# A change to a kernel

A Trainium2 kernel in raw Bass. Each change is traced through the code before it is run; then its result is given, and at the end why.

## The inputs

From the reference program:

~~~python
kernel_name = 'mk_adaln_d1_jaxref_r2_5b31fd'
~~~

The reference program's inputs, by name, type and shape:

~~~text
L0_attn_x: float32 [4, 2048, 512]
L0_attn_Wq: float32 [512, 512]
L0_attn_bq: float32 [512]
L0_attn_Wk: float32 [512, 512]
L0_attn_bk: float32 [512]
L0_attn_Wv: float32 [512, 512]
L0_attn_bv: float32 [512]
L0_attn_Wo: float32 [512, 512]
L0_attn_bo: float32 [512]
L0_ffn_w_gate: float32 [1408, 512]
L0_ffn_w_up: float32 [1408, 512]
L0_ffn_w_down: float32 [512, 1408]
L0_c: float32 [4, 512]
L0_wmod: float32 [512, 3072]
~~~

## The kernel

This version passes the check below. Parts that the changes do not touch are left out, as marked.

~~~python
from contextlib import ExitStack
import concourse.bass as bass
from concourse import mybir
ALU = mybir.AluOpType
ACT = mybir.ActivationFunctionType
AX = mybir.AxisListType
F32 = mybir.dt.float32
F16 = mybir.dt.float16
I32 = mybir.dt.int32
U32 = mybir.dt.uint32
P = 128
B, L, D = 4, 2048, 512
H, HD = 16, 32
BH = B * H
TOP = L // 5
NQ = TOP + TOP % 2
QT = -(-NQ // P)
# ... lines 18 to 20 left out
KC = D // P
FC = FF // P
TB = 4
N = TB * P
TILES = L // P
NT = B * TILES
KROWS = 3 * HD
# ... lines 28 to 41 left out
def need(eng, sem, value):
    if isinstance(value, int) and value <= 0:
        return
    eng.wait_ge(sem, value)
# ... lines 46 to 52 left out
class Memory:
    def __init__(self, nc, stack):
        self.nc, self.stack, self.used = nc, stack, []
    def sb(self, name, shape, dtype):
        return self.stack.enter_context(self.nc.sbuf_tensor(name, shape, dtype))
    def ps(self, name, shape):
        return self.stack.enter_context(self.nc.psum_tensor(name, shape, F32))
    def sem(self, name):
        self.used.append(self.nc.alloc_semaphore(name))
        return self.used[-1]
    def sems(self, name, n):
        return [self.sem(f"{name}{k}") for k in range(n)]
# ... lines 65 to 67 left out
def queries(nc, keep, io, scratch, con, proj, h_hi, h_lo):
    BLOCKS = B * L // N
    PER_B = L // N
    PROJ_IN = {2: 1, 6: 2, 9: 3}
    PROJ_AT = {5: 1, 8: 2, 11: 3}
    with ExitStack() as stack:
# ... lines 74 to 80 stand in the diff
        mv = m.sb("mv", [P, TB, 2], F32)
        rstd = m.sb("rstd", [P, TB], F32)
# ... lines 83 to 91 left out
        mm = [m.ps(f"q_mm{k}", [P, D]) for k in range(4)]
        nps = m.ps("nps", [P, N])
        pst = m.ps("p0_modT", [P, D])
# ... lines 95 to 97 left out
        c_silu, mod_ready, mod_done = keep.sem("c_silu"), keep.sem("mod_ready"), keep.sem("mod_done")
        modT_ready, modT_done = keep.sem("modT_ready"), keep.sem("modT_done")
# ... lines 100 to 112 left out
        with nc.Block() as block:
# ... lines 114 to 158 left out
            def _(pool):
                pool.memset(con["ident"][:, :], 0.0).then_inc(ident_done, 1)
                pool.wait_ge(ident_done, 1)
                pool.affine_select(out=con["ident"][:, :], in_=con["ident"][:, :], compare_op=ALU.not_equal, fill=1.0,
                                   base=0, pattern=[[-1, P]], channel_multiplier=1).then_inc(consts_ready, 1)
                pool.memset(half[:, :], -0.5).then_inc(half_set, 1)
                pool.wait_ge(half_set, 1)
                def inverse_deviation(n):
# ... lines 167 to 172 left out
                    pool.tensor_tensor(shift[:, :], mv[:, :, 0], rstd[:, :], ALU.mult).then_inc(var_eps, 1)
                    pool.wait_ge(var_eps, n * 3 + 3)
                    pool.tensor_scalar(shift[:, :], shift[:, :], -1.0, None, ALU.mult).then_inc(rstd_done, 1)
                def low_of_h(n):
                    for k in range(2):
                        half_of = slice(k * KC // 2, (k + 1) * KC // 2)
                        pool.wait_ge(hhi_done, n * 2 + k + 1)
# ... lines 180 to 187 stand in the diff
                    if n + 1 < BLOCKS:
                        low_of_h(n + 1)
            @block.vector
            def _(ve):
                def moments(n):
                    ve.wait_ge(x_loaded[n % 3], n // 3 * 16 + 16)
                    need(ve, mv_done, n)
                    for t in range(TB):
                        last = ve.bn_stats(stats[:, t, :], xt[n % 3][:, t, :])
                    last.then_inc(stats_done, 1)
                    ve.wait_ge(stats_done, n + 1)
                    need(ve, rstd_done, n)
                    for t in range(TB):
                        last = ve.bn_aggr(mv[:, t, :], stats[:, t, :])
                    last.then_inc(mv_done, 1)
                def low_of_weights(k):
                    ve.wait_ge(proj_hi, k + 1)
                    ve.scalar_tensor_tensor(out=proj[k][1][:, :, :], in0=wt[k % 2][:, :, :], scalar=W_UP,
                                            in1=proj[k][0][:, :, :], op0=ALU.mult, op1=ALU.subtract).then_inc(proj_lo, 1)
# ... lines 207 to 213 left out
                def norms(n):
                    ve.wait_ge(sq_done, n + 1)
                    need(ve, nrm_turned, n)
                    ve.tensor_reduce(nrm[:, :], sq[:, :, :].rearrange("p t (h r) -> p (t h) r", r=HD), AX.X,
                                     ALU.add).then_inc(nrm_done, 1)
                ve.wait_ge(consts_ready, 1)
                ve.tensor_copy(con["ident16"][:, :], con["ident"][:, :])
# ... lines 221 to 234 stand in the diff
                        moments(n + 2)
# ... lines 236 to 245 left out
            def _(act):
# ... lines 247 to 249 left out
                def center(n):
                    act.wait_ge(rstd_done, n + 1)
                    for t in range(TB):
                        last = act.activation(xt[n % 3][:, t, :], xt[n % 3][:, t, :], ACT.Identity, bias=shift[:, t:t + 1],
                                              scale=rstd[:, t:t + 1])
                    last.then_inc(xhat_done, 1)
# ... lines 256 to 274 left out
                def take_norms(n):
                    act.wait_ge(nrm_turned, n + 1)
                    need(act, nrm_stored, n * 16)
                    act.activation(nrmT[:, :], nps[0:H, :], ACT.Copy).then_inc(nrmT_done, 1)
                act.wait_ge(c_loaded, 16)
# ... lines 280 to 288 stand in the diff
                    if n >= 1:
# ... lines 290 to 302 left out
            def _(pe):
                def turn(n, chunks):
                    pe.wait_ge(xhat_done, n + 1)
                    for c in chunks:
                        need(pe, h_done, n * KC + c - 1)
                        for t in range(TB):
                            last = pe.transpose(tp[c % 2][:, t * P:(t + 1) * P], xt[n % 3][:, t, c * P:(c + 1) * P],
                                                con["ident"][:, :])
                        last.then_inc(h_turned, 1)
# ... lines 312 to 317 left out
                def query(n, t):
                    if t == 0:
                        pe.wait_ge(hlo_done, n * 2 + 2)
                    need(pe, q_done, n * TB - TB + t + 1)
                    for k in range(KC):
                        hi, lo = (s[n % 2][:, k, t * P:(t + 1) * P] for s in (h_hi, h_lo))
                        pe.matmul(mm[t][:, :], hi, wq_hi[:, k, :], start=k == 0, stop=False)
                        pe.matmul(mm[t][:, :], hi, wq_lo[:, k, :], start=False, stop=False)
                        last = pe.matmul(mm[t][:, :], lo, wq_hi[:, k, :], start=False, stop=k == KC - 1)
                    last.then_inc(q_ready, 1)
# ... lines 328 to 378 stand in the diff
    UNIT_IN = {2 * 8 + k - 1 if k else 1: k for k in range(UNITS)}
    with ExitStack() as stack:
# ... lines 381 to 384 left out
        v32 = m.sb("v32", [P, H, TB, VCOLS], F32)
        zeros = m.sb("zeros", [P, D], F32)
# ... lines 387 to 396 stand in the diff
        f_mg = m.sb("f_magic", [P, FF], F32)
        f_quant = m.sb("f_quant", [P, FF], F32)
        f_hi, f_lo = ([m.sb(f"f_{k}", [P, FC, P], F16),
                       spare[:, FF + at:FF + at + FF // 2].bitcast(F16).rearrange("p (c n) -> p c n", n=P)]
                      for k, at in (("hi", 0), ("lo", FF // 2)))
# ... lines 402 to 427 stand in the diff
        g_ps = [m.ps(f"g_ps{k}", [P, N]) for k in range(2)]
        bias_loaded, ones_set, zeros_set = keep.sem("bias_loaded"), keep.sem("ones_set"), keep.sem("zeros_set")
        h_in = keep.sems("h_in", 2)
# ... lines 431 to 433 left out
        wmod_in, mod2_ready, mod2_step, mod2_done, mod_stored = (
            keep.sems("wmod_in", 2), keep.sem("mod2_ready"), keep.sem("mod2_step"), keep.sem("mod2_done"), keep.sem("mod_stored"))
# ... lines 436 to 442 left out
        rows_set, list_step, marked = keep.sem("l_rows_set"), keep.sem("l_step"), keep.sem("l_marked")
        summed, taken, list_moved, list_in, list_turned = (keep.sem("l_summed"), keep.sem("l_taken"), keep.sem("l_moved"),
                                                           keep.sem("l_in"), keep.sem("l_turned"))
        (wk_hi, wk_lo), (wv_hi, wv_lo) = proj[1:3]
        o_blocks = scratch["o"].rearrange("b (j t p) d -> (b j) p t d", t=TB, p=P)
# ... lines 448 to 469 left out
        def last_unit(s, g):
            return UNIT_IN.get((s * GROUPS + g) // KC - 1)
        with nc.Block() as block:
            @block.sync
            def _(sp):
# ... lines 475 to 502 left out
                def store_keys(s):
                    b, j = divmod(ORDER[s], PER_B)
                    sp.wait_ge(klo_done, s + 1)
                    for part, t in ((0, k_hi), (1, k_lo)):
                        sp.dma_start(scratch["k"][part, b].rearrange("(c p) l -> p c l", p=P)[:, :, j * N:(j + 1) * N],
                                     t[:, :, :]).then_inc(k_stored, 16)
# ... lines 509 to 523 left out
                for k in range(2):
                    at = 2 * (k + 1) * D
                    sp.dma_start(work[k][:, :].rearrange("p (k n) -> p k n", k=KC),
                                 io["wmod"].rearrange("(k p) n -> p k n", p=P)[:, :, at:at + 2 * D]).then_inc(wmod_in[k], 16)
                sp.wait_ge(zeros_set, 1)
# ... lines 529 to 557 stand in the diff
            def _(pool):
                pool.iota(row_i[:, :, :], pattern=[[P, TILES], [0, QH]], base=0, channel_multiplier=1).then_inc(rows_set, 1)
# ... lines 560 to 562 left out
                def scale_unit(i):
                    n = columns(i)
                    pool.wait_ge(f_read, i + 1)
                    pool.tensor_tensor(blocks(f_quant[:, 0:n]), blocks(f_quant[:, 0:n]), per_block(f_scale[:, 0:n // BLK], n // BLK),
                                       ALU.mult).then_inc(f_done, 1)
                for s in range(BLOCKS):
                    if unit_at(s, 0) is not None:
                        scale_unit(unit_at(s, 0))
                    pool.wait_ge(khi_done, s + 1)
# ... lines 572 to 577 stand in the diff
                    n = columns(i)
                    nb = n // BLK
                    src, mg = f_src[i % 2][:, 0:n], f_mg[:, 0:n]
# ... lines 581 to 604 left out
                def low_of_unit(i, k):
                    if k < len(banks_of(i)):
                        c0, n = banks_of(i)[k]
                        ve.wait_ge(fhi_done, banks_before(i) + k + 1)
                        ve.scalar_tensor_tensor(out=f_lo[i % 2][:, c0:c0 + n, :],
                                                in0=bank_of(i, k)[:, 0:n * P].rearrange("p (c n) -> p c n", n=P),
                                                scalar=F_UP, in1=f_hi[i % 2][:, c0:c0 + n, :], op0=ALU.mult,
                                                op1=ALU.subtract).then_inc(flo_done, 1)
                def take_values(s, t):
                    if t == 0:
                        need(ve, v_stored, s * 16)
# ... lines 616 to 640 stand in the diff
                    ve.wait_ge(settled, k + 1)
                    ve.tensor_scalar(trial[:, :], best[:, :], 1 << (BITS - 1 - k), None, ALU.bitwise_or).then_inc(tried, 1)
                    ve.wait_ge(tried, k + 1)
                    ve.tensor_scalar(a[:, :], nrm[:, :], trial[:, :].bitcast(F32), None, ALU.is_ge, ALU.add,
                                     accum_out=count[:, :]).then_inc(counted, 1)
# ... lines 646 to 650 left out
                def rank(g):
# ... lines 652 to 671 left out
                    elif g == 6:
# ... lines 673 to 676 left out
                        ve.tensor_scalar(e[:, :], r[:, :], -1.0, None, ALU.add).then_inc(slot_done, 1)
                def codes():
                    for k in range(2):
                        ve.wait_ge(slot_turned, k + 1)
                        turned = g_ps[k][:, :].rearrange("p (t s h) -> p s t h", s=2, h=BH)
                        ve.tensor_copy(slotT[:, :, :].rearrange("p (s k t) h -> p s k t h", s=2, k=2)[:, :, k, :, :], turned)\
                          .then_inc(list_step, 1)
# ... lines 684 to 690 stand in the diff
                    ve.wait_ge(list_step, 6)
                    ve.tensor_scalar(low_i[:, :, :], low_i[:, :, :], LOW - 1, None, ALU.bitwise_and).then_inc(list_step, 1)
# ... lines 693 to 717 stand in the diff
                ve.memset(zeros[:, :], 0.0).then_inc(zeros_set, 1)
# ... lines 719 to 721 left out
                    ve.tensor_tensor(pair[:, k * BH:(k + 1) * BH], con["ident"][:, 0:BH], con["ident"][:, BH:P], ALU.add)\
                      .then_inc(pairs_set, 1)
                ve.memset(shift[:, 0:BH], 0.0).then_inc(pairs_set, 1)
                ve.tensor_copy(shift[:, BH:P], con["ident"][:, 0:BH]).then_inc(pairs_set, 1)
                ve.wait_ge(pairs_set, 5)
                ve.wait_ge(bias_loaded, 32)
                for s in range(BLOCKS):
                    for g in range(GROUPS):
# ... lines 730 to 732 left out
                            count_trial(k)
# ... lines 734 to 755 stand in the diff
                def high_of_unit(i, k):
                    if k < len(banks_of(i)):
                        c0, n = banks_of(i)[k]
                        act.wait_ge(f_turned, banks_before(i) + k + 1)
                        if k == 0 and i >= 2:
                            act.wait_ge(f_stored[i % 2], 16 * stores_through(i - 2))
# ... lines 762 to 771 stand in the diff
                        at = s * GROUPS + g
# ... lines 773 to 778 left out
                        if g == KC:
# ... lines 780 to 789 stand in the diff
                    for k in range(KC):
# ... lines 791 to 806 left out
                def turn_unit(i, k):
                    if k < len(banks_of(i)):
                        c0, n = banks_of(i)[k]
                        if k == 0:
                            pe.wait_ge(f_done, i + 1)
                            if i == 1:
                                pe.wait_ge(taken, PARTS)
# ... lines 814 to 817 left out
                        for c in range(n):
# ... lines 819 to 832 stand in the diff
                        pe.wait_ge(pairs_set, 5)
                    pe.wait_ge(counted, k + 1)
                    pe.matmul(c_ps[:, 0:1], pair[:, :], count[:, :], start=True, stop=True).then_inc(summed_up, 1)
                def offsets(g):
# ... lines 837 to 843 left out
                    elif g == 7:
                        pe.wait_ge(slot_done, 1)
                        for k in range(2):
                            for t in range(4):
                                at = (k * 4 + t) * P
# ... lines 849 to 867 stand in the diff
                for s in range(BLOCKS):
                    for g in range(GROUPS):
                        at = s * GROUPS + g
                        if g < KC:
# ... lines 872 to 890 stand in the diff
    FULL = 2 * (QT - 1)
    CH = FULL + 1
    HALF = L // 2
# ... lines 894 to 900 left out
# ... lines 901 to 908 stand in the diff
        q_max = [m.sb(f"q_max{u}", [KROWS, NQ], F16) for u in range(2)]
        q_exp = [m.sb(f"q_exp{u}", [KROWS + 2, NQ], F16) for u in range(2)]
# ... lines 911 to 914 left out
        zeros = m.sb("o_zeros", [P, D], F32)
# ... lines 916 to 926 left out
# ... lines 927 to 935 stand in the diff
# ... lines 936 to 938 left out
        o_done, o_turned, o_step, o_divided = (keep.sem("o_done"), keep.sem("o_turned"), keep.sem("o_step"),
# ... lines 940 to 946 stand in the diff
        k_d = [scratch["k"][part].rearrange("b (h r) l -> (b h) r l", r=HD) for part in range(2)]
        def rows_of(t, total=NQ):
            return min(P, total - t * P)
# ... lines 950 to 961 left out
        with nc.Block() as block:
# ... lines 963 to 1001 left out
            def in_turn(i, u, d):
# ... lines 1003 to 1005 left out
# ... lines 1006 to 1031 stand in the diff
                    if h % H == 0:
                        pool.wait_ge(o_zeroed, 16 * (L // N) * (h // H + 1))
                    for t in range(QT):
# ... lines 1035 to 1046 stand in the diff
                    scatter(h)
                for u in range(2):
                    pool.wait_ge(o_stored[u], 16 * QT * BH // 2)
            @block.vector
            def _(ve):
                ve.memset(k_exp[0][KROWS:KROWS + 2, :], 1.0).then_inc(kmax_ones, 1)
# ... lines 1053 to 1057 left out
                ident = con["ident"][:, :].rearrange("p (j r) -> p j r", r=HD)
                ve.tensor_reduce(group[:, :], ident, AX.X, ALU.add).then_inc(groups_set, 1)
                ve.tensor_reduce(same_row[:, :], con["ident"][:, :].rearrange("p (j r) -> p r j", r=HD), AX.X, ALU.add)\
# ... lines 1061 to 1328 left out
        TB = 4
# ... lines 1330 to 1438 left out
                def moments(t, t4):
                    ve.wait_ge(x2_done, t + 1)
                    ve.bn_stats(stats[:, :], x2[t4 % 4][:, :]).then_inc(fst_done, 1)
                    hold(ve, fst_done, t + 1, ve_held)
                    ve.bn_aggr(mv[:, :], stats[:, :]).then_inc(fmv_done, 1)
# ... lines 1444 to 1532 left out
                def modulate(t, b):
                    hold(pool, fmv_done, t + 1, pool_held)
                    pool.tensor_scalar(rstd[:, :], mv[:, 1:2], EPS, None, ALU.add).then_inc(fve_done, 1)
                    pool.wait_ge(fve_done, t + 1)
                    pool.tensor_tensor(rstd[:, :], rstd[:, :], half[:, :], ALU.pow).then_inc(frs_done, 1)
                    hold(pool, fxh_done, t + 1, pool_held)
                    pool.tensor_tensor(h[:, :], h[:, :], vec["cb"][:, b, :], ALU.mult).then_inc(cb_done, 1)
                    hold(pool, cb_done, t + 1, pool_held)
                    pool.tensor_tensor(h[:, :], h[:, :], vec["sb"][:, b, :], ALU.add).then_inc(h2_done, 1)
# ... lines 1542 to 1702 left out
def build(nc, io):
    with ExitStack() as top:
        keep = Memory(nc, top)
        def dram(name, shape, dtype):
            return nc.dram_tensor(name, shape, dtype, kind="Internal").ap()
        scratch = {
# ... lines 1709 to 1711 left out
            "q": dram("q_d", [B, L, D], F32),
            "k": dram("k_d", [2, B, D, L], F16),
# ... lines 1714 to 1720 stand in the diff
            "ident": keep.sb("ident", [P, P], F32),
            "ident16": keep.sb("ident16", [P, P], F16),
            "p_bias": keep.sb("p_bias", [P, 1], F32),
            "modT": keep.sb("modT", [P, 2, KC, B], F32),
            "c_silu": keep.sb("c_silu", [P, KC, B], F32),
            "chosen": keep.sb("chosen", [P, QT, BH], U32),
            "o_zeroed": keep.sem("o_zeroed"),
            "f_in": keep.sem("f_in"),
# ... lines 1729 to 1746 stand in the diff
        "w_up": "L0_ffn_w_up", "w_down": "L0_ffn_w_down", "cT": "L0_c", "wmod": "L0_wmod"}
_TURNED = ("wqT", "wkT", "wvT", "woT", "cT")
def kernel(**inputs):
# ... lines 1750 to 1754 left out
    arrays, io = {}, {}
# ... lines 1756 to 1763 left out
        io[name] = nc.dram_tensor(f"in_{name}", a.shape, _mybir.dt.from_np(a.dtype), kind="ExternalInput").ap()
# ... lines 1765 to 1768 left out
~~~

## The check

Each version is built for the chip and then run in the instruction-level simulator with its race detector on. The run must end, and the outputs must be finite and agree with the reference within bounds. A version can fail by a data race, a semaphore race, a deadlock, NaN or inf, wrong values, a read of memory that it has not written, or a refusal by the build. The simulator fills memory that was never written with NaN and refuses most reads of bytes that still belong to an earlier tile.

## Change 1, to the kernel above

~~~diff
--- before.py
+++ after.py
@@ -74,7 +74,7 @@
         m = Memory(nc, stack)
         cT = m.sb("cT", [P, KC, B], F32)
         wmod = m.sb("wmod", [P, KC, 2 * D], F32)
-        mods = m.sb("mods", [B, 2, D], F32)
+        mods = m.sb("mods", [32 + B, D], F32)
         wt = [m.sb(f"wt{u}", [P, KC, D], F32) for u in range(2)]
         xt = [m.sb(f"x{u}", [P, TB, D], F32) for u in range(3)]
         stats = m.sb("stats", [P, TB, 6], F32)
@@ -180,8 +180,8 @@
                         pool.tensor_tensor(h_lo[n % 2][:, half_of, :], h32[:, half_of, :], h_hi[n % 2][:, half_of, :],
                                            ALU.subtract).then_inc(hlo_done, 1)
                 inverse_deviation(0)
+                low_of_h(0)
                 inverse_deviation(1)
-                low_of_h(0)
                 for n in range(BLOCKS):
                     if n + 2 < BLOCKS:
                         inverse_deviation(n + 2)
@@ -221,14 +221,13 @@
                 ve.memset(con["p_bias"][:, :], P_LOG_UP)
                 moments(0)
                 ve.wait_ge(mod_ready, 1)
-                ve.tensor_copy(mods[:, 0, :], mm[0][0:B, :]).then_inc(mod_done, 1)
-                moments(1)
-                ve.wait_ge(mod_ready, 2)
-                ve.tensor_scalar(mods[:, 1, :], mm[1][0:B, :], 1.0, None, ALU.add).then_inc(mod_done, 1)
-                low_of_weights(0)
+                ve.tensor_copy(mods[0:B, :], mm[0][0:B, :]).then_inc(mod_done, 1)
+                ve.tensor_scalar(mods[32:32 + B, :], mm[1][32:32 + B, :], 1.0, None, ALU.add).then_inc(mod_done, 1)
                 ve.wait_ge(modT_ready, 1)
                 ve.tensor_copy(con["modT"][:, :, :, :], pst[:, 0:2 * KC * B].rearrange("p (s k b) -> p s k b", s=2, k=KC))\
                   .then_inc(modT_done, 1)
+                low_of_weights(0)
+                moments(1)
                 ve.wait_ge(bq_loaded, 16)
                 for n in range(BLOCKS):
                     if n + 2 < BLOCKS:
@@ -280,9 +279,9 @@
                 act.activation(con["c_silu"][:, :, :], cT[:, :, :], ACT.Silu).then_inc(c_silu, 1)
                 center(0)
                 high_of_weights(0)
-                center(1)
                 act.wait_ge(modT_done, 1)
                 modulate(0, range(KC))
+                center(1)
                 for n in range(BLOCKS):
                     if n + 1 < BLOCKS:
                         modulate(n + 1, range(0, 2))
@@ -328,51 +327,80 @@
                 pe.wait_ge(c_silu, 1)
                 for k in range(2):
                     pe.wait_ge(wmod_loaded[k], 16)
-                    for c in range(KC):
-                        last = pe.matmul(mm[k][0:B, :], con["c_silu"][:, c, :], wmod[:, c, k * D:(k + 1) * D],
+                for c in range(KC):
+                    for k in range(2):
+                        last = pe.matmul(mm[k][32 * k:32 * k + B, :], con["c_silu"][:, c, :], wmod[:, c, k * D:(k + 1) * D],
                                          start=c == 0, stop=c == KC - 1)
-                    last.then_inc(mod_ready, 1)
+                last.then_inc(mod_ready, 1)
                 pe.wait_ge(consts_ready, 1)
+                turn(0, range(0, 2))
                 pe.wait_ge(mod_done, 2)
                 for s in range(2):
+                    lanes = slice(32 * s, 32 * s + B)
                     for c in range(KC):
                         at = (s * KC + c) * B
-                        last = pe.transpose(pst[:, at:at + B], mods[:, s, c * P:(c + 1) * P], con["ident"][0:B, 0:B])
+                        last = pe.transpose(pst[:, at:at + B], mods[lanes, c * P:(c + 1) * P], con["ident"][lanes, lanes])
                 last.then_inc(modT_ready, 1)
-                turn(0, range(KC))
+                turn(0, range(2, KC))
                 pe.wait_ge(proj_lo, 1)
                 for n in range(BLOCKS):
-                    if n + 1 < BLOCKS:
-                        turn(n + 1, range(0, 2))
-                    query(n, 0)
-                    if n + 1 < BLOCKS:
-                        turn(n + 1, range(2, KC))
-                    query(n, 1)
+                    if n == 0:
+                        query(0, 0)
+                        turn(1, range(0, 2))
+                        query(0, 1)
+                        turn(1, range(2, KC))
+                    else:
+                        if n + 1 < BLOCKS:
+                            turn(n + 1, range(0, 2))
+                        query(n, 0)
+                        if n + 1 < BLOCKS:
+                            turn(n + 1, range(2, KC))
+                        query(n, 1)
                     if n >= 2:
                         turn_norms(n - 2)
                     query(n, 2)
                     query(n, 3)
                 for n in (BLOCKS - 2, BLOCKS - 1):
                     turn_norms(n)
-def keys_values(nc, keep, io, scratch, con, proj, h_hi, h_lo):
+def queries_of(t):
+    return min(P, NQ - t * P)
+def fetch_queries(pool, scratch, con, early, h):
+    q_rows = scratch["q"].rearrange("b l (h r) -> (b l h) r", r=HD)
+    u = h % 2
+    need(pool, early["q_cut"], h - 1)
+    for t in range(QT):
+        n = queries_of(t)
+        pool.indirect_dma_start(early["q_sel"][u][0:n, t, :], None, q_rows,
+                                bass.IndirectOffsetOnAxis(ap=con["chosen"][0:n, t, h:h + 1], axis=0))\
+            .then_inc(early["q_in"][u], 16)
+def cut_queries(pool, early, h):
+    u = h % 2
+    sel, split = early["q_sel"][u], early["q_split"][u]
+    pool.wait_ge(early["q_in"][u], (h // 2 + 1) * 16 * QT)
+    need(pool, early["q_turned"], h - 1)
+    pool.tensor_copy(split[:, :, 0:2 * HD].rearrange("p t (k r) -> p t k r", k=2),
+                     sel[:, :, :].unsqueeze(2).to_broadcast([P, QT, 2, HD])).then_inc(early["q_high"], 1)
+    pool.wait_ge(early["q_high"], h + 1)
+    pool.tensor_tensor(split[:, :, 2 * HD:3 * HD], sel[:, :, :], split[:, :, 0:HD], ALU.subtract).then_inc(early["q_cut"], 1)
+def keys_values(nc, keep, io, scratch, con, proj, h_hi, h_lo, early):
     BLOCKS = B * L // N
     PER_B = L // N
     ORDER = [BLOCKS - 2, BLOCKS - 1] + list(range(BLOCKS - 2))
     GROUPS = 2 * KC
     BITS = 31
     W = L // 2
-    LOW = 64
+    LOW = 32
+    LOW_BITS = 5
     HIGH = -(-NQ // LOW)
-    QUARTERS = 4
-    QH = BH // QUARTERS
-    HALF = LOW // 2
-    PARTS = 2 * QUARTERS
+    PARTS = 8
+    QH = BH // PARTS
+    SLOTS = HIGH * LOW
     CHOOSE = GROUPS
-    MODS_AT = {GROUPS + 1: 2, GROUPS + 3: 3, 2 * GROUPS + 1: 4, 2 * GROUPS + 3: 5}
+    MODS = 2 * GROUPS + 1
     RANK = 5 * GROUPS
     MARK = 6 * GROUPS + 1
     SUM = MARK + 2
-    LIST = 8 * GROUPS + 3
+    LIST = SUM + 2 * PARTS + 5
     GATE_UNITS = FF // P
     UNITS = GATE_UNITS + B
     F_STEPS = 7
@@ -387,10 +415,10 @@
         spare = m.sb("t_spare", [P, 3 * W], F32)
         bv = m.sb("bv", [P, D], F32)
         bk = m.sb("bk", [P, KC], F32)
-        mods = m.sb("mods2", [B, 4, D], F32)
-        sgn = m.sb("sgn", [B, D], F32)
-        mag = m.sb("mag", [B, D], F32)
-        raw = m.sb("raw", [B, D], F32)
+        mods = m.sb("mods2", [P, D], F32)
+        sgn = m.sb("sgn", [P, D], F32)
+        mag = m.sb("mag", [P, D], F32)
+        raw = m.sb("raw", [P, D], F32)
         work = [m.sb(f"work{u}", [P, 2 * KC * D], F32) for u in range(2)]
         f_src = [m.sb("f_src", [P, FF], F32), spare[:, 0:FF]]
         f_amax, f_scale, f_inv = (m.sb(f"f_{k}", [P, FF // BLK], F32) for k in ("amax", "scale", "inv"))
@@ -402,26 +430,26 @@
         nrm, a, e = (spare[:, k * W:(k + 1) * W] for k in range(3))
         r = m.sb("t_r", [P, W], F32)
         ones = m.sb("t_ones", [P, W], F32)
-        pair = m.sb("t_pair", [P, P], F32)
+        pair = m.sb("t_pair", [P, P], F16)
         shift = m.sb("t_shift", [P, P], F32)
         best = m.sb("t_best", [P, 1], I32)
         trial = m.sb("t_trial", [P, 1], I32)
-        count = m.sb("t_count", [P, 1], F32)
+        count = m.sb("t_count", [P, 1], F16)
         enough = m.sb("t_enough", [P, 1], I32)
         left = m.sb("t_left", [P, 1], F32)
         slotT = m.sb("l_slotT", [P, TILES, BH], F32)
         high_i = m.sb("l_high_i", [P, TILES, BH], I32)
         low_i = m.sb("l_low_i", [P, TILES, BH], I32)
-        high = m.sb("l_high", [P, QUARTERS, TILES, QH], F16)
-        low = m.sb("l_low", [P, QUARTERS, TILES, QH], F16)
+        high = m.sb("l_high", [P, PARTS, TILES, QH], F16)
+        low = m.sb("l_low", [P, PARTS, TILES, QH], F16)
         row_i = m.sb("l_row_i", [P, TILES, QH], I32)
         row = m.sb("l_row", [P, TILES, QH], F16)
         base_i = m.sb("l_base_i", [P, BH], I32)
         base = m.sb("l_base", [P, BH], F32)
         row_at = [m.sb(f"l_row_at{u}", [P, TILES, HIGH, QH], F16) for u in range(2)]
-        low_at = [w[:, :].bitcast(F16).rearrange("p (c t h) -> p c t h", c=HALF, t=TILES) for w in work]
-        blocks_of = m.sb("l_blocks", [HIGH * QH, QUARTERS, QH, LOW], F16)
-        lists = m.sb("l_lists", [BH, HIGH * LOW], F16)
+        low_at = [w[:, 0:LOW * TILES * QH // 2].bitcast(F16).rearrange("p (c t h) -> p c t h", c=LOW, t=TILES) for w in work]
+        blocks_of = m.sb("l_blocks", [HIGH * QH, PARTS, QH, LOW], F16)
+        lists = m.sb("l_lists", [BH, SLOTS], F16)
         mm = [m.ps(f"mm{k}", [P, D]) for k in range(4)]
         f_ps = m.ps("f_ps", [P, N])
         c_ps = m.ps("c_ps", [P, N])
@@ -529,29 +557,30 @@
                 for s in range(BLOCKS):
                     next_unit(s, 0)
                     done_unit(s, 0)
-                    if s == 7:
+                    if s == 6:
                         load_unit(1)
                     next_unit(s, KC)
-                    if 8 <= s < 8 + PER_B:
-                        sp.dma_start(o_blocks[s - 8], zeros[:, :].unsqueeze(1).to_broadcast([P, TB, D]))\
+                    if 1 <= s < 1 + PER_B:
+                        sp.dma_start(o_blocks[s - 1], zeros[:, :].unsqueeze(1).to_broadcast([P, TB, D]))\
                           .then_inc(con["o_zeroed"], 16)
-                    store_keys(s)
-                    if s == 3:
-                        sp.wait_ge(mod2_done, 4)
-                        sp.dma_start(scratch["mod"][:, 2:6, :], mods[:, :, :]).then_inc(mod_stored, 16)
-                    if s * GROUPS < SUM + PARTS <= (s + 1) * GROUPS:
+                    if s * GROUPS < SUM + 2 * PARTS <= (s + 1) * GROUPS:
                         sp.wait_ge(taken, PARTS)
                         for h in range(QH):
                             sp.dma_start(list_blocks[h], blocks_of[h:HIGH * QH:QH, :, h, :]).then_inc(list_moved, 16)
                         sp.wait_ge(list_moved, 16 * QH)
                         sp.dma_start(lists[:, :], scratch["list"]).then_inc(list_in, 16)
+                    store_keys(s)
+                    if s == 3:
+                        sp.wait_ge(mod2_done, 4)
+                        for n in range(4):
+                            sp.dma_start(scratch["mod"][:, 2 + n, :], mods[32 * n:32 * n + B, :]).then_inc(mod_stored, 16)
                     done_unit(s, KC)
                     if s + 2 < BLOCKS:
                         load_h(s + 2)
                     store_values(s)
                 sp.wait_ge(k_stored, 32 * BLOCKS)
                 sp.wait_ge(v_stored, 16 * BLOCKS)
-                sp.wait_ge(mod_stored, 16)
+                sp.wait_ge(mod_stored, 16 * 4)
                 for u in range(2):
                     sp.wait_ge(f_stored[u], 16 * stores_through(UNITS - 1 - (UNITS - 1 - u) % 2))
             @block.gpsimd
@@ -572,6 +601,15 @@
                     pool.tensor_tensor(k_lo[:, :, :], k32[:, :, :], k_hi[:, :, :], ALU.subtract).then_inc(klo_done, 1)
                     if unit_at(s, KC) is not None:
                         scale_unit(unit_at(s, KC))
+                    if s * GROUPS < LIST + 2 * GROUPS <= (s + 1) * GROUPS:
+                        for u in range(2):
+                            pool.memset(early["q_sel"][u][:, :, :], 0.0).then_inc(early["q_zero"], 1)
+                        pool.wait_ge(early["q_zero"], 2)
+                        pool.wait_ge(early["listed"], 2)
+                        for u in range(2):
+                            fetch_queries(pool, scratch, con, early, u)
+                        for u in range(2):
+                            cut_queries(pool, early, u)
             @block.vector
             def _(ve):
                 def quantise(i, step):
@@ -616,25 +654,26 @@
                     ve.wait_ge(v_ready, s * TB + t + 1)
                     ve.scalar_tensor_tensor(out=v32[:, :, t, 0:HD], in0=heads_of(mm[t][:, :]), scalar=1.0 / W_UP,
                                             in1=heads_of(bv[:, :]), op0=ALU.mult, op1=ALU.add).then_inc(v_done, 1)
-                def take_mod(k):
-                    n = k - 2
-                    ve.wait_ge(mod2_ready, n + 1)
-                    src = g_ps[n % 2][0:B, :]
-                    if k == 3:
-                        ve.tensor_copy(mods[:, n, :], src).then_inc(mod2_done, 1)
-                    elif k == 4:
-                        ve.tensor_scalar(mods[:, n, :], src, 1.0, None, ALU.add).then_inc(mod2_done, 1)
+                def take_mod(n):
+                    if n == 0:
+                        ve.wait_ge(mod2_ready, 1)
+                    lanes = slice(32 * n, 32 * n + B)
+                    src, out = g_ps[0][lanes, :], mods[lanes, :]
+                    if n == 1:
+                        ve.tensor_copy(out, src).then_inc(mod2_done, 1)
+                    elif n == 2:
+                        ve.tensor_scalar(out, src, 1.0, None, ALU.add).then_inc(mod2_done, 1)
                     else:
                         at = 4 * (n // 3)
-                        ve.tensor_scalar(sgn[:, :], src, 0.0, 0.5, ALU.is_ge, ALU.subtract).then_inc(mod2_step, 1)
-                        ve.tensor_copy(raw[:, :], src).then_inc(mod2_step, 1)
+                        ve.tensor_scalar(sgn[lanes, :], src, 0.0, 0.5, ALU.is_ge, ALU.subtract).then_inc(mod2_step, 1)
+                        ve.tensor_copy(raw[lanes, :], src).then_inc(mod2_step, 1)
                         ve.wait_ge(mod2_step, at + 2)
-                        ve.scalar_tensor_tensor(out=mag[:, :], in0=raw[:, :], scalar=-1.0, in1=raw[:, :], op0=ALU.mult,
-                                                op1=ALU.max).then_inc(mod2_step, 1)
+                        ve.scalar_tensor_tensor(out=mag[lanes, :], in0=raw[lanes, :], scalar=-1.0, in1=raw[lanes, :],
+                                                op0=ALU.mult, op1=ALU.max).then_inc(mod2_step, 1)
                         ve.wait_ge(mod2_step, at + 3)
-                        ve.tensor_scalar(mag[:, :], mag[:, :], 0.25, 2.0, ALU.max, ALU.mult).then_inc(mod2_step, 1)
+                        ve.tensor_scalar(mag[lanes, :], mag[lanes, :], 0.25, 2.0, ALU.max, ALU.mult).then_inc(mod2_step, 1)
                         ve.wait_ge(mod2_step, at + 4)
-                        ve.tensor_tensor(mods[:, n, :], sgn[:, :], mag[:, :], ALU.mult).then_inc(mod2_done, 1)
+                        ve.tensor_tensor(out, sgn[lanes, :], mag[lanes, :], ALU.mult).then_inc(mod2_done, 1)
                 def count_trial(k):
                     if k == 0:
                         ve.wait_ge(nrm_loaded, 32)
@@ -684,7 +723,7 @@
                     ve.wait_ge(list_step, 2)
                     ve.tensor_copy(low_i[:, :, :], slotT[:, :, :]).then_inc(list_step, 1)
                     ve.wait_ge(list_step, 3)
-                    ve.tensor_scalar(high_i[:, :, :], low_i[:, :, :], 6, None, ALU.arith_shift_right).then_inc(list_step, 1)
+                    ve.tensor_scalar(high_i[:, :, :], low_i[:, :, :], LOW_BITS, None, ALU.arith_shift_right).then_inc(list_step, 1)
                     ve.wait_ge(rows_set, 1 + B)
                     ve.tensor_copy(row[:, :, :], row_i[:, :, :]).then_inc(list_step, 1)
                     ve.tensor_copy(base[:, :], base_i[:, :]).then_inc(list_step, 1)
@@ -693,25 +732,25 @@
                     ve.wait_ge(list_step, 7)
                     for part, whole in ((high, high_i), (low, low_i)):
                         ve.tensor_copy(part[:, :, :, :].rearrange("p q t h -> p t q h"),
-                                       whole[:, :, :].rearrange("p t (q h) -> p t q h", q=QUARTERS)).then_inc(list_step, 1)
+                                       whole[:, :, :].rearrange("p t (q h) -> p t q h", q=PARTS)).then_inc(list_step, 1)
                     ve.wait_ge(list_step, 9)
-                def mark(p):
-                    q, s = divmod(p, 2)
-                    need(ve, summed, p - 1)
-                    if s == 0:
+                def mark(p, step):
+                    if step == 0:
+                        need(ve, summed, p - 1)
                         for c in range(HIGH):
-                            ve.scalar_tensor_tensor(out=row_at[q % 2][:, :, c, :], in0=high[:, q, :, :], scalar=float(c),
+                            ve.scalar_tensor_tensor(out=row_at[p % 2][:, :, c, :], in0=high[:, p, :, :], scalar=float(c),
                                                     in1=row[:, :, :], op0=ALU.is_equal, op1=ALU.mult)
-                    for c in range(HALF):
-                        made = ve.tensor_scalar(low_at[p % 2][:, c, :, :], low[:, q, :, :], float(s * HALF + c), None, ALU.is_equal)
-                    made.then_inc(marked, 1)
+                    else:
+                        for c in range(LOW):
+                            made = ve.tensor_scalar(low_at[p % 2][:, c, :, :], low[:, p, :, :], float(c), None, ALU.is_equal)
+                        made.then_inc(marked, 1)
                 def rows_of_tokens():
                     ve.wait_ge(list_turned, 1)
                     turned = c_ps[:, 0:QT * BH].rearrange("p (t h) -> p t h", h=BH)
                     ve.scalar_tensor_tensor(out=con["chosen"][:, 0:QT - 1, :], in0=turned[:, 0:QT - 1, :], scalar=float(H),
-                                            in1=base[:, :].unsqueeze(1).to_broadcast([P, QT - 1, BH]), op0=ALU.mult, op1=ALU.add)
+                                            in1=base[:, :].unsqueeze(1).to_broadcast([P, QT - 1, BH]), op0=ALU.mult, op1=ALU.add).then_inc(early["listed"], 1)
                     ve.scalar_tensor_tensor(out=con["chosen"][0:LOW, QT - 1, :], in0=turned[0:LOW, QT - 1, :], scalar=float(H),
-                                            in1=base[0:LOW, :], op0=ALU.mult, op1=ALU.add)
+                                            in1=base[0:LOW, :], op0=ALU.mult, op1=ALU.add).then_inc(early["listed"], 1)
                 ve.memset(v32[:, :, :, HD:VCOLS], 1.0).then_inc(ones_set, 1)
                 ve.wait_ge(ones_set, 1)
                 ve.sem_inc(v_done, TB)
@@ -734,22 +773,24 @@
                         if unit_at(s, g) is not None:
                             for step in (2 * (g % KC), 2 * (g % KC) + 1):
                                 quantise(unit_at(s, g), step)
-                        if g % KC and last_unit(s, g) is not None:
-                            low_of_unit(last_unit(s, g), g % KC - 1)
-                        if at - 1 in MODS_AT:
-                            take_mod(MODS_AT[at - 1])
+                        if g % KC >= 2 and last_unit(s, g) is not None:
+                            low_of_unit(last_unit(s, g), g % KC - 2)
+                        if 0 < at - MODS <= 4:
+                            take_mod(at - MODS - 1)
                         if g > KC:
                             take_values(s, g - KC - 1)
                         if 0 <= at - RANK < GROUPS:
                             rank(at - RANK)
                         if at == MARK - 1:
                             codes()
-                        if 0 <= at - MARK < PARTS:
-                            mark(at - MARK)
+                        if 0 <= at - MARK < 2 * PARTS:
+                            mark(*divmod(at - MARK, 2))
                         if at == LIST + 1:
                             rows_of_tokens()
                         if 0 <= k < BITS:
                             keep_trial(k)
+                        if g % KC == KC - 1 and last_unit(s, g) is not None:
+                            low_of_unit(last_unit(s, g), 2)
                     take_values(s, TB - 1)
             @block.scalar
             def _(act):
@@ -762,10 +803,9 @@
                         act.activation(f_hi[i % 2][:, c0:c0 + n, :], bank_of(i, k)[:, 0:n * P].rearrange("p (c n) -> p c n", n=P),
                                        ACT.Copy, scale=F_UP).then_inc(fhi_done, 1)
                 def take_sums(p):
-                    q, s = divmod(p, 2)
                     act.wait_ge(summed, p + 1)
-                    act.activation(blocks_of[:, q, :, s * HALF:(s + 1) * HALF],
-                                   g_ps[p % 2][0:HIGH * QH, :].rearrange("p (l h) -> p h l", h=QH), ACT.Copy).then_inc(taken, 1)
+                    act.activation(blocks_of[:, p, :, :], g_ps[p % 2][0:HIGH * QH, 0:LOW * QH].rearrange("p (l h) -> p h l", h=QH),
+                                   ACT.Copy).then_inc(taken, 1)
                 act.wait_ge(bias_loaded, 32)
                 for s in range(BLOCKS):
                     for g in range(GROUPS):
@@ -780,10 +820,10 @@
                             act.wait_ge(k_done, s * KC + KC)
                             need(act, k_stored, s * 32)
                             act.activation(k_hi[:, :, :], k32[:, :, :], ACT.Copy).then_inc(khi_done, 1)
-                        if last_unit(s, g) is not None:
-                            high_of_unit(last_unit(s, g), g % KC)
-                        if 0 <= at - SUM < PARTS:
-                            take_sums(at - SUM)
+                        if g % KC and last_unit(s, g) is not None:
+                            high_of_unit(last_unit(s, g), g % KC - 1)
+                        if 0 <= at - SUM < 2 * PARTS and (at - SUM) % 2 == 0:
+                            take_sums((at - SUM) // 2)
             @block.tensor
             def _(pe):
                 def three(out, s_hi, s_lo, m_hi, m_lo):
@@ -819,14 +859,14 @@
                             last = pe.transpose(bank_of(i, k)[:, c * P:(c + 1) * P], f_quant[:, (c0 + c) * P:(c0 + c + 1) * P],
                                                 con["ident"][:, :])
                         last.then_inc(f_turned, 1)
-                def modulation(k):
-                    n = k - 2
-                    pe.wait_ge(wmod_in[n // 2], 16)
-                    need(pe, mod2_done, n - 1)
+                def modulations():
+                    for k in range(2):
+                        pe.wait_ge(wmod_in[k], 16)
                     for c in range(KC):
-                        at = (c * 2 + n % 2) * D
-                        last = pe.matmul(g_ps[n % 2][0:B, :], con["c_silu"][:, c, :], work[n // 2][:, at:at + D],
-                                         start=c == 0, stop=c == KC - 1)
+                        for n in range(4):
+                            at = (c * 2 + n % 2) * D
+                            last = pe.matmul(g_ps[0][32 * n:32 * n + B, :], con["c_silu"][:, c, :], work[n // 2][:, at:at + D],
+                                             start=c == 0, stop=c == KC - 1)
                     last.then_inc(mod2_ready, 1)
                 def add_halves(k):
                     if k == 0:
@@ -849,19 +889,18 @@
                                 last = pe.transpose(g_ps[k][:, t * P:(t + 1) * P], e[:, at:at + P], con["ident"][:, :])
                             last.then_inc(slot_turned, 1)
                 def list_sums(p):
-                    q, s = divmod(p, 2)
                     pe.wait_ge(marked, p + 1)
                     if p < 2:
                         pe.wait_ge(list_step, 2)
                     need(pe, taken, p - 1)
                     for t in range(TILES):
-                        last = pe.matmul(g_ps[p % 2][0:HIGH * QH, :], row_at[q % 2][:, t, :, :], low_at[p % 2][:, :, t, :],
+                        last = pe.matmul(g_ps[p % 2][0:HIGH * QH, 0:LOW * QH], row_at[p % 2][:, t, :, :], low_at[p % 2][:, :, t, :],
                                          start=t == 0, stop=t == TILES - 1)
                     last.then_inc(summed, 1)
                 def turn_lists():
                     pe.wait_ge(list_in, 16)
                     for t in range(QT):
-                        n = min(P, HIGH * LOW - t * P)
+                        n = min(P, SLOTS - t * P)
                         last = pe.matmul(c_ps[0:n, t * BH:(t + 1) * BH], lists[:, t * P:t * P + n], con["ident16"][0:BH, 0:BH],
                                          start=True, stop=True)
                     last.then_inc(list_turned, 1)
@@ -872,19 +911,19 @@
                             keys(s, g)
                         else:
                             values(s, g - KC)
-                        if last_unit(s, g) is not None:
-                            turn_unit(last_unit(s, g), g % KC)
-                        if at in MODS_AT:
-                            modulation(MODS_AT[at])
+                        if g % KC and last_unit(s, g) is not None:
+                            turn_unit(last_unit(s, g), g % KC - 1)
+                        if at == MODS:
+                            modulations()
                         if 0 <= at - CHOOSE < BITS:
                             add_halves(at - CHOOSE)
                         if 0 <= at - RANK < GROUPS:
                             offsets(at - RANK)
-                        if 0 <= at - SUM < PARTS:
-                            list_sums(at - SUM)
+                        if 0 <= at - SUM < 2 * PARTS and (at - SUM) % 2 == 0:
+                            list_sums((at - SUM) // 2)
                         if at == LIST:
                             turn_lists()
-def attend(nc, keep, scratch, con, ffn):
+def attend(nc, keep, scratch, con, ffn, early):
     STEPS = 8
     PER = TILES // STEPS
     PB = 4
@@ -901,8 +940,7 @@
     CHUNKS_AT = {0: ((1, 3), (1, 4)), 2: ((1, 5), (1, 6)), 4: ((2, 0), (2, 1)), 6: ((2, 2),)}
     with ExitStack() as stack:
         m = Memory(nc, stack)
-        q_sel = [m.sb(f"q_sel{u}", [P, QT, HD], F32) for u in range(2)]
-        q_split = [m.sb(f"q_split{u}", [P, QT, KROWS], F16) for u in range(2)]
+        q_split, q_cut, q_turned = (early[k] for k in ("q_split", "q_cut", "q_turned"))
         k_max = [m.sb(f"k_max{u}", [KROWS, L], F16) for u in range(2)]
         k_exp = [m.sb(f"k_exp{u}", [KROWS + 2, L], F16) for u in range(2)]
         v_tok = [m.sb(f"v_tok{u}", [P, TILES, VCOLS], F32) for u in range(2)]
@@ -927,9 +965,8 @@
         ps_out = m.ps("ps_out", [P, 512])
         ps_misc = m.ps("ps_misc", [P, 512])
         kmax_ones, o_pad, top_zero, zeros_set = keep.sem("k_ones"), keep.sem("o_pad"), keep.sem("top_zero"), keep.sem("o_zeros_set")
-        q_zero, q_in, q_high, q_cut = keep.sem("q_zero"), keep.sems("q_in", 2), keep.sem("q_high"), keep.sem("q_cut")
         km_in, ke_in, v_in = keep.sems("km_in", 2), keep.sems("ke_in", 2), keep.sems("v_in", 2)
-        q_turned, qsel_done = keep.sem("q_turned"), keep.sem("qsel_done")
+        qsel_done = keep.sem("qsel_done")
         max_ready, max_done, top_step, top_done = (keep.sem("max_ready"), keep.sem("max_done"), keep.sem("top_step"),
                                                    keep.sem("top_done"))
         rows_ready, rows_done = keep.sem("rows_ready"), keep.sem("rows_done")
@@ -940,7 +977,6 @@
                                                keep.sem("o_divided"))
         o_stored = keep.sems("o_stored", 2)
         o_zeroed = con["o_zeroed"]
-        q_rows = scratch["q"].rearrange("b l (h r) -> (b l h) r", r=HD)
         o_rows = scratch["o"].rearrange("b l (h r) -> (b l h) r", r=HD)
         o_blocks = scratch["o"].rearrange("b (j t p) d -> b j p t d", t=TB, p=P)
         v_d = scratch["v"].rearrange("b h p t r -> (b h) p t r")
@@ -1006,26 +1042,6 @@
                 return (h + (2 - (u + d) % 2)) * 8
             @block.gpsimd
             def _(pool):
-                for u in range(2):
-                    pool.memset(q_sel[u][:, :, :], 0.0).then_inc(q_zero, 1)
-                pool.wait_ge(q_zero, 2)
-                def fetch(h):
-                    u = h % 2
-                    need(pool, q_cut, h - 1)
-                    for t in range(QT):
-                        n = rows_of(t)
-                        pool.indirect_dma_start(q_sel[u][0:n, t, :], None, q_rows,
-                                                bass.IndirectOffsetOnAxis(ap=con["chosen"][0:n, t, h:h + 1], axis=0))\
-                            .then_inc(q_in[u], 16)
-                def cut(h):
-                    u = h % 2
-                    pool.wait_ge(q_in[u], (h // 2 + 1) * 16 * QT)
-                    need(pool, q_turned, h - 1)
-                    pool.tensor_copy(q_split[u][:, :, 0:2 * HD].rearrange("p t (k r) -> p t k r", k=2),
-                                     q_sel[u][:, :, :].unsqueeze(2).to_broadcast([P, QT, 2, HD])).then_inc(q_high, 1)
-                    pool.wait_ge(q_high, h + 1)
-                    pool.tensor_tensor(q_split[u][:, :, 2 * HD:3 * HD], q_sel[u][:, :, :], q_split[u][:, :, 0:HD], ALU.subtract)\
-                        .then_inc(q_cut, 1)
                 def scatter(h):
                     u = h % 2
                     pool.wait_ge(o_divided, h + 1)
@@ -1035,12 +1051,11 @@
                         n = rows_of(t, TOP)
                         pool.indirect_dma_start(o_rows, bass.IndirectOffsetOnAxis(ap=con["chosen"][0:n, t, h:h + 1], axis=0),
                                                 o_rows_of[u][0:n, t, :], None).then_inc(o_stored[u], 16)
-                fetch(0)
-                fetch(1)
                 for h in range(BH):
-                    cut(h)
+                    if h >= 2:
+                        cut_queries(pool, early, h)
                     if h + 2 < BH:
-                        fetch(h + 2)
+                        fetch_queries(pool, scratch, con, early, h + 2)
                     if h >= 4:
                         scatter(h - 4)
                 for h in range(BH - 4, BH):
@@ -1714,7 +1729,7 @@
             "h": dram("h_d", [2, B * L // N, P, KC, N], F16),
             "v": dram("v_d", [B, H, P, TILES, VCOLS], F32),
             "nrm": dram("nrm_d", [B, H, L], F32),
-            "list": dram("list_d", [BH, -(-NQ // 64) * 64], F16),
+            "list": dram("list_d", [BH, -(-NQ // 32) * 32], F16),
             "o": dram("o_d", [B, L, D], F32),
         }
         con = {
@@ -1729,18 +1744,25 @@
             "held": {e: keep.sem(f"{e}_held") for e in ("ve", "pool", "act", "sp")},
         }
         wo = tuple(keep.sb(f"wo_{k}", [P, KC, D], F16) for k in ("hi", "lo"))
+        early_q = {
+            "q_sel": [keep.sb(f"q_sel{u}", [P, QT, HD], F32) for u in range(2)],
+            "q_split": [keep.sb(f"q_split{u}", [P, QT, KROWS], F16) for u in range(2)],
+            "q_in": keep.sems("q_in", 2),
+        }
+        for name in ("q_zero", "q_high", "q_cut", "q_turned", "listed"):
+            early_q[name] = keep.sem(name)
         with ExitStack() as early:
             e = Memory(nc, early)
             proj = [tuple(e.sb(f"{w}_{k}", [P, KC, D], F16) for k in ("hi", "lo")) for w in ("wq", "wk", "wv")] + [wo]
             h_hi, h_lo = ([e.sb(f"h_{k}{u}", [P, KC, N], F16) for u in range(2)] for k in ("hi", "lo"))
             queries(nc, e, io, scratch, con, proj, h_hi, h_lo)
-            keys_values(nc, e, io, scratch, con, proj, h_hi, h_lo)
+            keys_values(nc, e, io, scratch, con, proj, h_hi, h_lo, early_q)
             e.clear_sems()
         ffn = {
             "gu": [[keep.sb(f"gu{part}{w}", [P, KC, FF], F16) for w in range(2)] for part in range(2)],
             "dn": [keep.sb(f"dn{part}", [P, FC, D], F16) for part in range(2)],
         }
-        attend(nc, keep, scratch, con, ffn)
+        attend(nc, keep, scratch, con, ffn, early_q)
         feed_forward(nc, keep, io, scratch, con, proj, ffn)
 _INS = {"x": "L0_attn_x", "wqT": "L0_attn_Wq", "wkT": "L0_attn_Wk", "wvT": "L0_attn_Wv", "woT": "L0_attn_Wo",
         "bq": "L0_attn_bq", "bk": "L0_attn_bk", "bv": "L0_attn_bv", "bo": "L0_attn_bo", "w_gate": "L0_ffn_w_gate",
~~~

### Trace

1. Hunks in order.
 - `mods` becomes [36, D].
 - Pool runs `low_of_h(0)` before `inverse_deviation(1)`; DVE takes both modulation rows after one `mod_ready`; ACT runs `center(1)` after `modulate(0)`.
 - PE puts the two products at partitions 0 and 32 of mm[0] and mm[1], splits `turn(0)`, and reorders n=0.
 - New `fetch_queries` and `cut_queries`; LOW 32, PARTS 8, new MODS and LIST.
 - `mods2`, `sgn`, `mag`, `raw` become [P, D]; `pair` and `count` become F16; list tiles are reshaped.
 - SP: unit 1 loads at s==6, o zeroing starts at s=1, the list move precedes `store_keys`, four mod stores.
 - Pool prefetches at s=10.
 - `take_mod`, `mark`, `low_of_unit`, `high_of_unit`, `turn_unit`, `list_sums`, `take_sums` are rescheduled.
 - `attend` loses q setup; `build` makes `early_q`.

2. First phase, deadlock? PE waits c_silu and both wmod loads, gives `mod_ready`=1, then `turn(0, 0..1)` waits xhat_done 1. That needs `center(0)`, rstd_done 1 and `moments(0)`, the last being before DVE's `mod_ready` wait. DVE makes two `mod_done`, PE transposes, `modT_done` frees ACT's `modulate(0)`. `turn(0, 2..3)` needs h_done 1 and 2, which that modulate gives. `low_of_weights(0)` needs proj_hi, produced before ACT's `modT_done` wait.

3. Does Pool's early `low_of_h(0)` close? It waits hhi_done 1 and 2. The producer is in left-out lines; ACT's printed order has `modulate(0, range(KC))` before `center(1)`, so a producer inside modulate closes it. Then rstd_done 2 releases `center(1)`, and `turn(1)` follows `query(0,1)`. `query(0,0)` waits hlo_done 2, independent of block 1. No cycle among the printed lines.

4. Operands of the mod products. mm[1][32:36] is column tile 32; mods[32:36] and ident[32:36,32:36] share start partition 32, and that diagonal block is an identity. The s=0 and s=1 transposes write one bank, `pst`, from row tiles 0 and 32 with no wait. The Trainium skill's PSUM page warns that different row tiles must not write one bank at once and measured an error at 4 fp32 columns. On silicon this is a real hazard; the two are in one PE queue, and whether the simulator reports it is not shown. It stays open as a B risk.

5. Constants. NQ=410, QT=4, HIGH=13, SLOTS=416, QH=8, GROUPS=8, BLOCKS=16. MODS=17, RANK=40, MARK=49, SUM=51, LIST=72. HIGH*QH=104 rows and LOW*QH=256 columns fit one bank. Last list tile: 416-384=32=LOW, so `chosen[0:LOW, QT-1]` reads exactly what `turn_lists` wrote; `queries_of(3)`=26 is inside it. low_at uses 2048 of the 4096 floats in work. The DRAM list is 13*32=416 wide. Unselected code -1 shifts to -1 and matches no c.

6. Marks and sums. mark(p,0) at 49+2p, mark(p,1) at 50+2p, list_sums(p) and take_sums(p) at 51+2p. mark(2,0) at 53 needs summed 1, from at=51: row_at[0] and low_at[0] are free. list_sums(2) at 55 needs taken 1. Last: mark(7,1) at 64, sum and take at 65. turn_unit(1,0) at 69 waits taken 8: met. SP condition 64 < 67 <= 72 selects s=8; eight moves give list_moved 128=16*QH. list_in precedes PE's at=72.

7. Modulations at at=17. Four column tiles at 0, 32, 64, 96 of g_ps[0], each in its own quadrant. Does the interleaved start=True wipe a neighbour? The Trainium skill's PSUM page clears bits per bank and written quadrant only, and calls groups in different quadrants independent. DVE reads at 18..21 after mod2_ready, whose increment is on the last matmul. mod2_step runs 2,3,4 and then 6,7,8; mod2_done reaches 4 before SP's s==3 wait. Four stores give 64=16*4.

8. load_unit(1) at s==6 writes into spare[0:FF]. Is spare still in use? PE's slot transposes of e at at=47 come after values(5,3), so v_done does not cover them. But e starts at 2048, and f_lo in spare ends at 2*FF <= 3072, so FF <= 1536 and no overlap. nrm and a are touched by DVE's rank, issued before take_values(5,3) on DVE's FIFO, and SP's s=5 store of v32 comes after that. f_lo of unit 1, which may reach e, is written only after turn_unit(1), on PE behind those transposes.

9. Unit steps. turn k at g%KC=k+1, high the same, low k=0,1 at g%KC=2,3 and k=2 at the end of 3. Can DVE's quantise of the next unit wait for f_turned at g%KC=3 while PE needs DVE? PE's turn comes before add_halves in its iteration, and the counting trials are over by at=38, long before unit 1 at 64. No cycle appears; the bank waits are left out.

10. F16 count. The count per partition is at most W=1024, exact in F16, and `pair` is 0/1, so the sum is exact. `accum_out=count` with ADD into F16 might meet the builder's low-precision check; whether an allowance surrounds it is left out. If a left-out line multiplies pair or count with an F32 partner, dtypes would mix; the printed matmul uses pair with count, both F16.

11. Early queries. At s=10 (80 < 88 <= 88) Pool memsets both q_sel, waits q_zero 2 and listed 2 (DVE at at=73), then gathers. Rows beyond 26 are zero from the memset. cut(0) waits q_in[0] 64 and q_high 1 and gives q_cut 1; cut(1) waits q_high 2. In attend, h=0 fetches 2 needing q_cut 1; cut(2) waits q_in[0] 128 and q_turned 1, so counts continue. scratch["q"] was written in the earlier block; its stores' wait is left out. `e.clear_sems()` does not touch these keep semaphores.

12. Space. early_q is 1024+1536=2560 bytes. Keys phase: mods -6144, blocks_of -4096 and smaller savings, so it shrinks. Queries phase: mods -2048, net +512. Feed-forward keeps 2560 bytes that attend used to free; its total cannot be formed. o zeroing at s=1..4 writes blocks 0..3 as before, after zeros_set.

13. Weighing. No printed line fails for certain. Remaining risks are the builder's view of the F16 accumulator, then the two row tiles in `pst`, then a stale name or space in left-out lines. The riskiest new access, Pool's early gather through `chosen`, is closed by `pool.wait_ge(early["listed"], 2)`. The forecast is a pass.

Verdict before the run: it passes the check (chance of passing: 66 in 100).

### Result

The version failed with a data race.

~~~text
PsumBankConflict: PSUM bank conflict (core 0): PE WRITE(p0_modT) and the earlier PE WRITE(p0_modT) both use PSUM bank 7, partitions 0-31, and nothing orders them: the earlier instruction is PE instruction #20 and engine PE is only synchronized with PE instructions through #8. PSUM collision: two Tensor Engine matmuls from different row tiles (stationary operands at SBUF partitions 0 and 32, tiling mode 32x128) write the same PSUM bank quadrant (partitions 0-127 and 0-127) without ordering. The PE array runs different row tiles of one tiling mode concurrently; on trn2 this is NRT error 1004 (PSUM_COLLISION) at 4 or more fp32 columns per matmul and silently wrong sums at 1-2 columns.
Prior Instruction I-1279 :  PE Matmult out=[dt.float32@p0_modT_set+12:[[512, 128], [1, 4]]] in=[dt.float32@ident_set:[[128, 4], [1, 4]], dt.float32@mods_set+384:[[512, 4], [1, 128]]] start_tensor_calc=True stop_tensor_calc=True is_transpose=True tile_size=(32, 128) tile_position=(0, 0) 
Current Instruction I-1280 :  PE Matmult out=[dt.float32@p0_modT_set+16:[[512, 128], [1, 4]]] in=[dt.float32@ident_set+4128:[[128, 4], [1, 4]], dt.float32@mods_set+16384:[[512, 4], [1, 128]]] start_tensor_calc=True stop_tensor_calc=True is_transpose=True tile_size=(32, 128) tile_position=(32, 0) 
~~~

## Trying a fix

Step 4 left this open. I-1279 is the s=0, c=3 transpose, I-1280 the s=1, c=0 transpose; both write `p0_modT`, bank 7, from row tiles 0 and 32. PE must wait for the first row's completion; that keeps the single product pass and the stacked `mods`.

~~~diff
--- before.py
+++ after.py
@@ -224,5 +224,5 @@
                 ve.tensor_copy(mods[0:B, :], mm[0][0:B, :]).then_inc(mod_done, 1)
                 ve.tensor_scalar(mods[32:32 + B, :], mm[1][32:32 + B, :], 1.0, None, ALU.add).then_inc(mod_done, 1)
-                ve.wait_ge(modT_ready, 1)
+                ve.wait_ge(modT_ready, 2)
                 ve.tensor_copy(con["modT"][:, :, :, :], pst[:, 0:2 * KC * B].rearrange("p (s k b) -> p s k b", s=2, k=KC))\
                   .then_inc(modT_done, 1)
@@ -337,9 +337,10 @@
                 pe.wait_ge(mod_done, 2)
                 for s in range(2):
+                    need(pe, modT_ready, s)
                     lanes = slice(32 * s, 32 * s + B)
                     for c in range(KC):
                         at = (s * KC + c) * B
                         last = pe.transpose(pst[:, at:at + B], mods[lanes, c * P:(c + 1) * P], con["ident"][lanes, lanes])
-                last.then_inc(modT_ready, 1)
+                    last.then_inc(modT_ready, 1)
                 turn(0, range(2, KC))
                 pe.wait_ge(proj_lo, 1)
~~~

The last s=0 transpose raises `modT_ready` to 1, PE waits for it before row tile 32 writes `pst`, and DVE copies only at 2. PE's wait depends only on its own earlier transposes, so it adds no cycle, and no space changes. The four products in `g_ps[0]` differ in column tiles and share their rows. The remaining risk is a later fault in the rescheduled key phase or the early gathers, which this early stop hid. Chance of passing: 75 in 100.

The patched version passed the check.

The run confirms that PE's wait on `modT_ready` removes the conflict and that the rest of the change passes with it; the patched version was not run on a chip. The patch cures the fault. It gives up only the overlap between the s=0 and s=1 transposes into `pst`, and DVE still copies after all eight. The single product pass and the stacked `mods` stay. The wait is one cure and not the only one, although the try says that PE must wait: s=1 transposes sent to a PSUM tensor in another bank would also keep the two row tiles apart.

## Why change 1 failed

The deciding rule, in the message and on the Trainium skill's PSUM page, is that TensorE writes from different row tiles of one tiling mode into one bank and quadrant need an order; queue order does not supply it, and disjoint columns do not help. Before the change both modulation rows sat at partitions 0 to B-1, so all eight transposes shared one row tile. A chip can meet the fault too: each transpose writes B=4 fp32 columns, the width from which that page reports the error.

The trace in hindsight. Step 4 reached the exact pair of writes, then left the point open because "whether the simulator reports it is not shown". Step 13 ranked it below the F16 accumulator and concluded "No printed line fails for certain." The assumption was that one PE queue might satisfy the checker. Step 4 had itself called this "a real hazard" on silicon, which was reason enough to forecast a failure.

Step 10's doubt about `accum_out=count` in F16 did not come true: the build accepted those lines, and the patched version passes with them unchanged. Step 3 misread the PE order with "`turn(1)` follows `query(0,1)`": the code puts `turn(1, range(0, 2))` between `query(0, 0)` and `query(0, 1)`, which played no part in the failure.

To carry over. When a change alters the row tile, the PSUM output or the ordering of a matmul or transpose, compare the row tiles of all unsynchronised TensorE writes to each PSUM bank quadrant; neither queue order nor disjoint columns separates different row tiles of one tiling mode.
